# A change to a kernel

A Trainium2 kernel in Tile. Each change is traced through the code before it is run; then its result is given, and at the end why.

## The inputs

From the reference program:

~~~python
kernel_name = 'mk_adj_resnorm_d2_adj_256_a046ff'
def setup_inputs(seed: int = 0):
    np.random.seed(seed)
    _w = jnp.asarray
    def _rec_inputs():
        import jax
        import jax.numpy as jnp
        _gk = jax.random.key(seed)
        x = -0.0003929 + 0.9999 * jax.random.normal(jax.random.fold_in(_gk, 1), (16, 1024, 256), jnp.float32)
        _w = (1.0 + jnp.arange(1024, dtype=jnp.float32)) ** -0.5
        _w = _w / _w.mean()
        _pij = jnp.clip(0.03125 * _w[:, None] * _w[None, :], 0.0, 1.0)
        _a = jax.random.uniform(jax.random.fold_in(_gk, 2), (1024, 1024)) < _pij
        _a = jnp.logical_or(_a, jnp.swapaxes(_a, -1, -2))
        _a = jnp.logical_or(_a, jnp.eye(1024, dtype=bool))
        _af = _a.astype(jnp.float32)
        _af = _af * jax.random.uniform(jax.random.fold_in(_gk, 3), (1024, 1024), jnp.float32, 0.05, 1)
        adj = _af
        return x, adj
    x, adj = _rec_inputs()
    def _L0_gnn_setup():
        import jax, jax.numpy as jnp
        import numpy as np
        EPS = 1e-05
        def _batchnorm(x, gamma, beta):
            mu = jnp.mean(x, axis=0)
            var = jnp.var(x, axis=0)
            return (x - mu) * jax.lax.rsqrt(var + EPS) * gamma + beta
        key = jax.random.key(seed)
        ks = jax.random.split(key, 4)
        b, n, d, h, o = (32, 2048, 256, 512, 256)
        features = jax.random.normal(ks[0], (b, n, d), dtype=jnp.float32)
        A = jax.random.uniform(ks[1], (n, n), dtype=jnp.float32)
        lim1 = float(np.sqrt(6.0 / (d + h)))
        W1 = jax.random.uniform(ks[2], (h, d), minval=-lim1, maxval=lim1, dtype=jnp.float32)
        b1 = jnp.zeros((h,), jnp.float32)
        lim2 = float(np.sqrt(6.0 / (h + o)))
        W2 = jax.random.uniform(ks[3], (o, h), minval=-lim2, maxval=lim2, dtype=jnp.float32)
        b2 = jnp.zeros((o,), jnp.float32)
        g1 = jnp.ones((h,), jnp.float32)
        be1 = jnp.zeros((h,), jnp.float32)
        g2 = jnp.ones((o,), jnp.float32)
        be2 = jnp.zeros((o,), jnp.float32)
        return {'features': features, 'A': A, 'W1': W1, 'b1': b1, 'g1': g1, 'be1': be1, 'W2': W2, 'b2': b2, 'g2': g2, 'be2': be2}
    _L0_gnn_all = _L0_gnn_setup()
    _L0_gnn_in = {k: v for k, v in _L0_gnn_all.items() if k in ('W1', 'b1', 'g1', 'be1', 'W2', 'b2', 'g2', 'be2', )}
    del _L0_gnn_all
    def _L1_gnn_setup():
        import jax, jax.numpy as jnp
        import numpy as np
        HEADS = 4
        key = jax.random.key(seed)
        k1, k2, k3 = jax.random.split(key, 3)
        B, N, C = (16, 1024, 256)
        x = jax.random.normal(k1, (B, N, C), dtype=jnp.float32)
        para = jnp.ones((1, C, 32, 32), dtype=jnp.float32)
        adj = jax.random.normal(k2, (N, N), dtype=jnp.float32)
        kv_w = jax.random.normal(k3, (C, 2 * C), dtype=jnp.float32) * 0.02
        return {'x': x, 'para': para, 'adj': adj, 'kv_w': kv_w}
    _L1_gnn_all = _L1_gnn_setup()
    _L1_gnn_in = {k: v for k, v in _L1_gnn_all.items() if k in ('para', 'kv_w', )}
    del _L1_gnn_all
    return {
        "x": x,
        "adj": adj,
        "L0_gnn_W1": _L0_gnn_in["W1"],
        "L0_gnn_b1": _L0_gnn_in["b1"],
        "L0_gnn_g1": _L0_gnn_in["g1"],
        "L0_gnn_be1": _L0_gnn_in["be1"],
        "L0_gnn_W2": _L0_gnn_in["W2"],
        "L0_gnn_b2": _L0_gnn_in["b2"],
        "L0_gnn_g2": _L0_gnn_in["g2"],
        "L0_gnn_be2": _L0_gnn_in["be2"],
        "L1_gnn_para": _L1_gnn_in["para"],
        "L1_gnn_kv_w": _L1_gnn_in["kv_w"],
    }
~~~

## The kernel

This version passes the check below.

~~~python
from contextlib import ExitStack
import concourse.bass as bass
import concourse.tile as tile
from concourse import mybir
from concourse.bass import ts
from concourse.masks import make_identity
from concourse._compat import with_exitstack
F32 = mybir.dt.float32
AF = mybir.ActivationFunctionType
OP = mybir.AluOpType
AX = mybir.AxisListType
PSUM = bass.MemoryType.PSUM
DRAM = bass.MemoryType.DRAM
P = 128
EPS = 1e-5
HEADS = 4
@with_exitstack
def gnn_norm_attention_kernel(
    ctx: ExitStack,
    tc: tile.TileContext,
    x: bass.AP,
    adj: bass.AP,
    W1: bass.AP,
    b1: bass.AP,
    g1: bass.AP,
    be1: bass.AP,
    W2: bass.AP,
    b2: bass.AP,
    g2: bass.AP,
    be2: bass.AP,
    para: bass.AP,
    kv_w: bass.AP,
    out: bass.AP,
):
    nc = tc.nc
    B, N, C = x.shape
    H = W1.shape[0]
    NT = N // P
    CT = C // P
    HT = H // P
    FB = 512
    NH = N // FB
    HD = C // HEADS
    scale = (1.0 + 1e-6) / (HD**0.5 + 1e-6)
    const = ctx.enter_context(tc.tile_pool(name="const", bufs=1))
    dram = ctx.enter_context(tc.tile_pool(name="dram", bufs=1, space=DRAM))
    ctx.enter_context(tc.manual_schedule())
    ident = const.tile([P, P], F32, name="ident")
    make_identity(nc, ident)
    ones = const.tile([P, 1], F32, name="ones")
    nc.vector.memset(ones, 1.0)
    mhalf = const.tile([P, NT], F32, name="mhalf")
    nc.vector.memset(mhalf, -0.5)
    def rsqrt(dst, src, add):
        n = src.shape[1]
        if add:
            nc.gpsimd.tensor_scalar(dst, src, add, None, op0=OP.add)
            src = dst
        nc.gpsimd.tensor_tensor(dst, src, mhalf[:, :n], OP.pow)
    def load_vec(src, n, name):
        t = const.tile([P, n], F32, name=name)
        with nc.allow_non_contiguous_dma(reason="a few hundred numbers"):
            nc.sync.dma_start(t, src.rearrange("(c p) -> p c", p=P))
        return t
    yT_all = dram.tile([B, P, CT, N], F32, name="yT")
    yT_dram = [yT_all[b] for b in range(B)]
    s2 = const.tile([P, CT], F32, name="s2")
    t2 = const.tile([P, CT], F32, name="t2")
    with ExitStack() as l0:
        w0 = l0.enter_context(tc.tile_pool(name="w0", bufs=1))
        hp = l0.enter_context(tc.tile_pool(name="hp", bufs=12))
        W1T = w0.tile([P, CT, H], F32, name="W1T")
        W2T = w0.tile([P, HT, C], F32, name="W2T")
        st1 = w0.tile([P, HT, B * NH, 6], F32, name="st1")
        units = [(b, h) for b in range(B) for h in range(NH)]
        KEEP = 8
        h_dram = [dram.tile([P, HT, FB], F32, name=f"h{u}") for u in range(len(units) - KEEP)]
        hT = {}
        st2 = w0.tile([P, CT, B * NH, 6], F32, name="st2")
        aggT = []
        def bn_affine(st, n, g, be, bias, s, t, add_bias, name):
            mv = w0.tile([P, n, 2], F32, name=f"mv_{name}")
            for c in range(n):
                nc.vector.bn_aggr(mv[:, c, :], st[:, c].rearrange("p k s -> p (k s)"))
            mu = w0.tile([P, n], F32, name=f"mu_{name}")
            if add_bias:
                nc.vector.tensor_add(mu, mv[:, :, 0], bias)
                nc.vector.tensor_sub(mu, bias, mu)
            else:
                nc.vector.tensor_scalar_mul(mu, mv[:, :, 0], -1.0)
            var = w0.tile([P, n], F32, name=f"var_{name}")
            nc.vector.tensor_copy(var, mv[:, :, 1])
            rs = w0.tile([P, n], F32, name=f"rs_{name}")
            rsqrt(rs, var, EPS)
            nc.vector.tensor_mul(s, rs, g)
            nc.vector.tensor_mul(mu, mu, s)
            nc.vector.tensor_add(t, mu, be)
        with ExitStack() as ph1:
            ahp = ph1.enter_context(tc.tile_pool(name="ahp", bufs=1))
            xp = ph1.enter_context(tc.tile_pool(name="xp", bufs=2))
            aggp = ph1.enter_context(tc.tile_pool(name="aggp", bufs=2))
            ps = ph1.enter_context(tc.tile_pool(name="ps1", bufs=4, space=PSUM))
            adj_r = adj.rearrange("(c p) m -> p c m", p=P)
            A = []
            for i in range(0, NT, 2):
                t = hp.tile([P, 2, N], F32, tag="h", name=f"A{i}")
                nc.sync.dma_start(t, adj_r[:, i : i + 2, :])
                A += [t[:, 0, :], t[:, 1, :]]
            xts = {}
            def load_x(b):
                if b < B:
                    xts[b] = xp.tile([P, NT, C], F32, tag="x", name=f"x{b}")
                    nc.sync.dma_start(xts[b], x[b].rearrange("(c p) d -> p c d", p=P))
            w1n = xp.tile([P, HT, C], F32, tag="w1n", bufs=1, name="w1n")
            nc.sync.dma_start(w1n, W1.rearrange("(c p) d -> p c d", p=P))
            w2n = xp.tile([P, CT, H], F32, tag="w2n", bufs=1, name="w2n")
            nc.sync.dma_start(w2n, W2.rearrange("(c p) d -> p c d", p=P))
            load_x(0)
            b1t, g1t, be1t = (load_vec(v, HT, n) for v, n in ((b1, "b1t"), (g1, "g1t"), (be1, "be1t")))
            b2t, g2t, be2t = (load_vec(v, CT, n) for v, n in ((b2, "b2t"), (g2, "g2t"), (be2, "be2t")))
            load_x(1)
            deg = w0.tile([P, NT], F32, name="deg")
            diag = w0.tile([P, NT], F32, name="diag")
            scr = w0.tile([P, P], F32, name="scr")
            for i in range(NT):
                blk = A[i][:, ts(i, P)]
                nc.vector.tensor_add(blk, blk, ident)
                nc.vector.tensor_reduce(deg[:, i : i + 1], A[i], AX.X, OP.add)
                nc.vector.scalar_tensor_tensor(
                    scr, blk, 1.0, ident, op0=OP.mult, op1=OP.mult, accum_out=diag[:, i : i + 1]
                )
            for c in range(HT):
                p = ps.tile([P, FB], F32, tag="a", name="pw1")
                for k in range(CT):
                    nc.tensor.transpose(p[:, ts(k, P)], w1n[:, c, ts(k, P)], ident)
                nc.scalar.copy(W1T[:, :, ts(c, P)], p[:, :C].rearrange("p (k f) -> p k f", k=CT))
            for c in range(CT):
                p = ps.tile([P, FB], F32, tag="a", name="pw2")
                for k in range(HT):
                    nc.tensor.transpose(p[:, ts(k, P)], w2n[:, c, ts(k, P)], ident)
                nc.scalar.copy(W2T[:, :, ts(c, P)], p.rearrange("p (k f) -> p k f", k=HT))
            pd = ps.tile([P, FB], F32, tag="a", name="pd")
            for j in range(NT):
                for i in range(NT):
                    nc.tensor.matmul(
                        pd[:, j : j + 1], A[i][:, ts(j, P)], ones, start=(i == 0), stop=(i == NT - 1)
                    )
            nc.vector.tensor_add(deg, deg, pd[:, :NT])
            nc.vector.tensor_sub(deg, deg, diag)
            dinv = w0.tile([P, NT], F32, name="dinv")
            rsqrt(dinv, deg, 0.0)
            AhT = ahp.tile([P, NT, N], F32, name="AhT")
            for i in range(NT):
                nc.vector.tensor_scalar_mul(A[i], A[i], dinv[:, i : i + 1])
            for j in range(NT):
                for h in range(NH):
                    p = ps.tile([P, FB], F32, tag="a", name="pat")
                    for k in range(FB // P):
                        i = h * (FB // P) + k
                        nc.tensor.transpose(p[:, ts(k, P)], A[i][:, ts(j, P)], ident)
                    if h % 2:
                        nc.vector.tensor_scalar_mul(AhT[:, j, ts(h, FB)], p, dinv[:, j : j + 1])
                    else:
                        nc.scalar.mul(AhT[:, j, ts(h, FB)], p, dinv[:, j : j + 1])
            def aggregate(b):
                aggT.append(aggp.tile([P, CT, N], F32, tag="agg", name=f"agg{b}"))
                for c in range(CT):
                    for h in range(NH):
                        p = ps.tile([P, FB], F32, tag="a", name="pa")
                        for k in range(NT):
                            nc.tensor.matmul(
                                p,
                                xts[b][:, k, ts(c, P)],
                                AhT[:, k, ts(h, FB)],
                                start=(k == 0),
                                stop=(k == NT - 1),
                            )
                        nc.scalar.copy(aggT[b][:, c, ts(h, FB)], p)
                load_x(b + 2)
            def hidden(b, h, f):
                p = ps.tile([P, FB], F32, tag="h", name="ph")
                for k in range(CT):
                    nc.tensor.matmul(
                        p,
                        W1T[:, k, ts(f, P)],
                        aggT[b][:, k, ts(h, FB)],
                        start=(k == 0),
                        stop=(k == CT - 1),
                    )
                return p
            for b in range(B + 1):
                if b < B:
                    aggregate(b)
                if b > 0:
                    for h in range(NH):
                        u = (b - 1) * NH + h
                        hT[u] = hp.tile([P, HT, FB], F32, tag="h", name=f"hT{u}")
                        for f in range(HT):
                            p = hidden(b - 1, h, f)
                            nc.scalar.copy(hT[u][:, f, :], p)
                            nc.vector.bn_stats(st1[:, f, u, :], p)
                        if u < len(units) - KEEP:
                            nc.sync.dma_start(h_dram[u], hT.pop(u))
        s1 = w0.tile([P, HT], F32, name="s1")
        t1 = w0.tile([P, HT], F32, name="t1")
        bn_affine(st1, HT, g1t, be1t, b1t, s1, t1, True, "bn1")
        with ExitStack() as ph2:
            yp = ph2.enter_context(tc.tile_pool(name="yp", bufs=3))
            ps = ph2.enter_context(tc.tile_pool(name="ps2", bufs=4, space=PSUM))
            order = list(range(len(units) - KEEP, len(units))) + list(range(len(units) - KEEP))
            def fetch(u):
                hT[u] = hp.tile([P, HT, FB], F32, tag="h", name=f"hL{u}")
                nc.sync.dma_start(hT[u], h_dram[u])
            def first(u):
                for f in range(HT):
                    nc.scalar.activation(
                        hT[u][:, f, :], hT[u][:, f, :], AF.Relu, bias=t1[:, f : f + 1], scale=s1[:, f : f + 1]
                    )
            def second(u):
                b, h = units[u]
                y = yp.tile([P, CT, FB], F32, tag="y", name=f"y{u}")
                for c in range(CT):
                    p = ps.tile([P, FB], F32, tag="a", name="po")
                    for k in range(HT):
                        nc.tensor.matmul(
                            p, W2T[:, k, ts(c, P)], hT[u][:, k, :], start=(k == 0), stop=(k == HT - 1)
                        )
                    nc.vector.tensor_scalar(y[:, c, :], p, b2t[:, c : c + 1], None, op0=OP.add)
                    nc.vector.bn_stats(st2[:, c, b * NH + h, :], y[:, c, :])
                nc.sync.dma_start(yT_dram[b][:, :, ts(h, FB)], y)
                hT.pop(u)
            AHEAD = 4
            for u in order[KEEP : KEEP + AHEAD]:
                fetch(u)
            for k in range(len(units) + 1):
                if k < len(units):
                    first(order[k])
                if k > 0:
                    second(order[k - 1])
                    if KEEP + AHEAD + k - 1 < len(units):
                        fetch(order[KEEP + AHEAD + k - 1])
        bn_affine(st2, CT, g2t, be2t, None, s2, t2, False, "bn2")
    NP = HEADS // 2
    den_lo, den_hi = 1e-20, 1e30
    keep = ctx.enter_context(tc.tile_pool(name="keep", bufs=1))
    RD = keep.tile([P, B * NT, HEADS], F32, name="RD")
    ones32 = keep.tile([P, 32], F32, name="ones32")
    nc.vector.memset(ones32, 1.0)
    ones64 = None
    kvw = keep.tile([P, CT, 2 * C], F32, name="kvw")
    para_sb = keep.tile([P, CT, N], F32, name="para_sb")
    adj_sb = keep.tile([P, NT, N], F32, name="adj_sb")
    def load_weights():
        nc.sync.dma_start(kvw, kv_w.rearrange("(c p) f -> p c f", p=P))
        for i in range(0, NT, 2):
            nc.sync.dma_start(
                adj_sb[:, i : i + 2, :], adj[i * P : (i + 2) * P, :].rearrange("(c p) m -> p c m", p=P)
            )
        nc.sync.dma_start(para_sb, para.rearrange("o (c p) h w -> p c (o h w)", p=P))
    def ln_stats(sm, r, name):
        st = sm.tile([P, 6], F32, tag="st", name=f"st_{name}")
        nc.vector.bn_stats(st, r)
        mv = sm.tile([P, 2], F32, tag="mv", name=f"mv_{name}")
        nc.vector.bn_aggr(mv, st)
        rs = sm.tile([P, 1], F32, tag="rs", name=f"rs_{name}")
        rsqrt(rs, mv[:, 1:2], EPS)
        return mv, rs
    def ln_apply(dst, r, mv, rs):
        nc.vector.tensor_scalar(dst, r, mv[:, 0:1], rs, op0=OP.subtract, op1=OP.mult)
    def fast():
      with ExitStack() as fx:
        pool = lambda name, bufs, **k: fx.enter_context(tc.tile_pool(name=name, bufs=bufs, **k))
        ldp = pool("ldp", 3)
        x1p = pool("x1p", 21)
        x1Tp = pool("x1Tp", 1)
        crp = pool("crp", 1)
        wgp = pool("wgp", NT)
        kp = pool("kp", 2 * CT)
        qp = pool("qp", CT + 1)
        vp = pool("vp", 2)
        ep = pool("ep", 5)
        accp = pool("accp", 3)
        otp = pool("otp", 3)
        sm = pool("sm", 4)
        rp = pool("rp", 4)
        ps_s = pool("ps_s", 2, space=PSUM)
        ps_o = pool("ps_o", 1, space=PSUM)
        ps_t = pool("ps_t", 3, space=PSUM)
        yts, xrs, x1s, x1Ts, css, crows, mvs, wgs = {}, {}, {}, {}, {}, {}, {}, {}
        kTs, qTs, vs, S, E, ACC, O, OT, DT = {}, {}, {}, {}, {}, {}, {}, {}, {}
        pg = {}
        def load(b, j):
            yts[b, j] = ldp.tile([P, CT, P], F32, tag="yt", name=f"yt{b}_{j}")
            nc.sync.dma_start(yts[b, j], yT_dram[b][:, :, ts(j, P)])
            xrs[b, j] = ldp.tile([P, C], F32, tag="xr", name=f"xr{b}_{j}")
            nc.sync.dma_start(xrs[b, j], x[b, ts(j, P), :])
        def bn2(b, j):
            for c in range(CT):
                t = yts[b, j][:, c, :]
                nc.vector.tensor_scalar(t, t, s2[:, c : c + 1], t2[:, c : c + 1], op0=OP.mult, op1=OP.add)
        def begin(b):
            x1Ts[b] = x1Tp.tile([P, CT, N], F32, tag="x1T", name=f"x1T_{b}")
            css[b] = sm.tile([P, NT], F32, tag="cs", name=f"cs_{b}")
        def ln1_a(b, j):
            p = ps_t.tile([P, FB], F32, tag="t", name="py")
            for c in range(CT):
                nc.tensor.transpose(p[:, ts(c, P)], yts[b, j][:, c, :], ident)
            x1s[b, j] = x1p.tile([P, C], F32, tag="x1", name=f"x1_{b}_{j}")
            nc.vector.tensor_add(x1s[b, j], p[:, :C], xrs[b, j])
            mvs[b, j] = ln_stats(sm, x1s[b, j], f"a{b}_{j}")
        def ln1_b(b, j):
            r = x1s[b, j]
            ln_apply(r, r, *mvs.pop((b, j)))
            nc.vector.tensor_reduce(css[b][:, j : j + 1], r, AX.X, OP.add)
        def x1_t(b, j):
            p = ps_t.tile([P, FB], F32, tag="t", name="px")
            for c in range(CT):
                nc.tensor.transpose(p[:, ts(c, P)], x1s[b, j][:, ts(c, P)], ident)
            nc.scalar.copy(x1Ts[b][:, :, ts(j, P)], p[:, :C].rearrange("p (c n) -> p c n", c=CT))
        def crow(b):
            nc.vector.tensor_scalar_mul(css[b], css[b], 1.0 / C)
            crows[b] = crp.tile([P, N], F32, tag="crow", name=f"crow_{b}")
            for h in range(NH):
                p = ps_t.tile([P, FB], F32, tag="t", name="pc")
                for k in range(FB // P):
                    j = h * (FB // P) + k
                    nc.tensor.transpose(p[:, ts(k, P)], css[b][:, j : j + 1].to_broadcast([P, P]), ident)
                nc.scalar.copy(crows[b][:, ts(h, FB)], p)
        def wg_a(b, i):
            t = wgp.tile([P, N], F32, tag="wg", name=f"wg_{b}_{i}")
            wgs[b, i] = t
            nc.scalar.activation(t, crows[b], AF.Abs, bias=css[b][:, i : i + 1], scale=-1.0)
            nc.scalar.activation(t, t, AF.Tanh, scale=-0.5)
        def wg_b(b, i):
            t = wgs[b, i]
            nc.vector.scalar_tensor_tensor(t, t, 1.0, adj_sb[:, i, :], op0=OP.add, op1=OP.mult)
        def keys(b, c, h):
            if h == 0:
                kTs[b, c] = kp.tile([P, N], F32, tag="kT", name=f"kT_{b}_{c}")
            p = ps_t.tile([P, FB], F32, tag="t", name="pk")
            for k in range(CT):
                nc.tensor.matmul(
                    p, kvw[:, k, ts(c, P)], x1Ts[b][:, k, ts(h, FB)], start=(k == 0), stop=(k == CT - 1)
                )
            nc.scalar.copy(kTs[b, c][:, ts(h, FB)], p)
        def values(b, j):
            if j == 0:
                vs[b] = vp.tile([P, NT, C], F32, tag="v", name=f"v_{b}")
            p = ps_t.tile([P, FB], F32, tag="t", name="pv")
            for a in range(2):
                for k in range(CT):
                    nc.tensor.matmul(
                        p[:, ts(a, C)],
                        x1Ts[b][:, k, ts(j + a, P)],
                        kvw[:, k, C:],
                        start=(k == 0),
                        stop=(k == CT - 1),
                    )
            nc.scalar.copy(vs[b][:, j : j + 2, :], p.rearrange("p (a c) -> p a c", a=2))
        def graph(b, m):
            h, c, k = m // (CT * NT), m // NT % CT, m % NT
            if k == 0:
                pg[b] = ps_t.tile([P, FB], F32, tag="t", name="pg")
                if h == 0:
                    qTs[b, c] = qp.tile([P, N], F32, tag="qT", name=f"qT_{b}_{c}")
            nc.tensor.matmul(
                pg[b], x1s[b, k][:, ts(c, P)], wgs[b, k][:, ts(h, FB)], start=(k == 0), stop=(k == NT - 1)
            )
            if k == NT - 1:
                qs = qTs[b, c][:, ts(h, FB)]
                nc.vector.tensor_mul(qs, pg[b], para_sb[:, c, ts(h, FB)])
                nc.vector.tensor_scalar(qs, qs, 0.0, scale, op0=OP.max, op1=OP.mult)
        def step(g):
            b, s = divmod(g, NS)
            hf, pair, cp = s // (NP * NT // 2), s // (NT // 2) % NP, s % (NT // 2)
            return b, hf, pair, cp
        def scores(g):
            b, hf, pair, cp = step(g)
            for a in range(2):
                cb = 2 * cp + a
                t = ps_s.tile([P, 2, FB], F32, tag="s", name=f"s{g}_{a}")
                for h in range(2):
                    nc.tensor.matmul(
                        t[:, h, :],
                        kTs[b, pair][h * HD : (h + 1) * HD, ts(cb, P)],
                        qTs[b, pair][h * HD : (h + 1) * HD, ts(hf, FB)],
                        start=True,
                        stop=True,
                    )
                S[g, a] = t
        def exps(g):
            for a in range(2):
                E[g, a] = ep.tile([P, 2, FB], F32, tag="e", name=f"e{g}_{a}")
                nc.scalar.activation(E[g, a], S.pop((g, a)), AF.Exp)
        def sums(g):
            b, hf, pair, cp = step(g)
            if cp == 0:
                ACC[b, hf, pair] = accp.tile([P, 2, FB], F32, tag="acc", name=f"acc{g}")
                nc.vector.tensor_add(ACC[b, hf, pair], E[g, 0], E[g, 1])
            else:
                for a in range(2):
                    nc.vector.tensor_add(ACC[b, hf, pair], ACC[b, hf, pair], E[g, a])
        def attend(g):
            b, hf, pair, cp = step(g)
            if cp == 0:
                O[b, hf, pair] = ps_o.tile([P, FB], F32, tag="o", name=f"o{g}")
            for a in range(2):
                cb = 2 * cp + a
                for h in range(2):
                    nc.tensor.matmul(
                        O[b, hf, pair][h * HD : (h + 1) * HD, :],
                        vs[b][:, cb, pair * P + h * HD : pair * P + (h + 1) * HD],
                        E[g, a][:, h, :],
                        start=(cb == 0),
                        stop=(cb == NT - 1),
                    )
                E.pop((g, a))
            if cp == NT // 2 - 1:
                t = otp.tile([P, FB], F32, tag=f"ot{pair}", bufs=2 - pair, name=f"ot{g}")
                nc.scalar.copy(t, O.pop((b, hf, pair)))
                OT[b, hf, pair] = t
        def dens(b, hf):
            p = ps_t.tile([P, FB], F32, tag="t", name="pd")
            for pair in range(NP):
                acc = ACC.pop((b, hf, pair))
                for h in range(2):
                    k = 32 * (2 * pair + h)
                    nc.tensor.matmul(p[k : k + 32, :], ones32, acc[:, h, :], start=True, stop=True)
            DT[b, hf] = otp.tile([P, FB], F32, tag="dt", bufs=1, name=f"dt{b}_{hf}")
            nc.scalar.copy(DT[b, hf], p)
        R = {}
        def finish_a(b, i):
            hf, k = divmod(i, FB // P)
            p = ps_t.tile([P, FB], F32, tag="t", name="pf")
            for pair in range(NP):
                nc.tensor.transpose(p[:, ts(pair, P)], OT[b, hf, pair][:, ts(k, P)], ident)
            nc.tensor.transpose(p[:, C : C + P], DT[b, hf][:, ts(k, P)], ident)
            rd = RD[:, b * NT + i, :]
            nc.vector.reciprocal(rd, p[:, C : C + P].rearrange("p (h r) -> p h r", r=32)[:, :, 0])
            r = rp.tile([P, C], F32, tag="r", name=f"r_{b}_{i}")
            nc.vector.tensor_mul(
                r.rearrange("p (h d) -> p h d", h=HEADS),
                p[:, :C].rearrange("p (h d) -> p h d", h=HEADS),
                rd.unsqueeze(2).to_broadcast([P, HEADS, HD]),
            )
            nc.vector.tensor_add(r, r, x1s.pop((b, i)))
            R[b, i] = (r, ln_stats(sm, r, f"z{b}_{i}"))
        def finish_b(b, i):
            r, mr = R.pop((b, i))
            ln_apply(r, r, *mr)
            nc.sync.dma_start(out[b, ts(i, P), :], r)
        NS = NT // 2 * NP * NH
        at = {}
        def put(w, s, f, *a):
            at.setdefault(w * NS + s, []).append((f, a))
        for b in range(B):
            put(b - 2, 4, begin, b)
            for j in range(NT):
                put(b - 2, 3 + j, load, b, j)
                put(b - 2, 4 + j, bn2, b, j)
                put(b - 2, 5 + j, ln1_a, b, j)
                put(b - 2, 6 + j, ln1_b, b, j)
                put(b - 2, 7 + j, x1_t, b, j)
            put(b - 2, 7 + NT, crow, b)
            for i in range(NT):
                put(b - 2, 8 + NT + i, wg_a, b, i)
                put(b - 2, 8 + NT + i, wg_b, b, i)
            n = 0
            kv = [(keys, (b, c, h)) for c in range(CT) for h in range(NH)]
            kv += [(values, (b, j)) for j in range(0, NT, 2)]
            for n, (f, a) in enumerate(kv):
                put(b - 1, n * 5 // len(kv), f, *a)
            ng = CT * NH * NT
            for m in range(ng):
                put(b - 1, 6 + m * 10 // ng, graph, b, m)
            for i in range(NT):
                hf = i // (FB // P)
                s = (hf + 1) * (NS // NH)
                if i % (FB // P) == 0:
                    put(b, s, dens, b, hf)
                put(b, s + 1 + i % (FB // P), finish_a, b, i)
                put(b, s + 2 + i % (FB // P), finish_b, b, i)
        last = max(at)
        nsteps = B * NS
        load_weights_at = -2 * NS + 3
        for g in range(min(at), max(last, nsteps - 1) + 1):
            if 0 <= g + 1 < nsteps:
                scores(g + 1)
                exps(g + 1)
            if 0 <= g < nsteps:
                sums(g)
            for f, a in at.get(g, []):
                f(*a)
            if g == load_weights_at:
                load_weights()
            if 0 <= g < nsteps:
                attend(g)
    fast()
    with ExitStack() as cx:
        sm = cx.enter_context(tc.tile_pool(name="smc", bufs=1))
        psc = cx.enter_context(tc.tile_pool(name="psc", bufs=1, space=PSUM))
        flat = RD.rearrange("p a h -> p (a h)")
        mm = sm.tile([P, 4], F32, name="mm")
        nc.vector.tensor_reduce(mm[:, 0:1], flat, AX.X, OP.max)
        nc.vector.tensor_reduce(mm[:, 1:2], flat, AX.X, OP.min)
        nc.vector.tensor_scalar(mm[:, 2:3], mm[:, 0:1], 1.0 / den_lo, None, op0=OP.is_le)
        nc.vector.tensor_scalar(mm[:, 3:4], mm[:, 1:2], 1.0 / den_hi, None, op0=OP.is_ge)
        pf = psc.tile([1, 2], F32, name="pflag")
        nc.tensor.matmul(pf, ones, mm[:, 2:4], start=True, stop=True)
        fl = sm.tile([1, 2], F32, name="fl")
        nc.vector.tensor_copy(fl, pf)
        bad = sm.tile([1, 1], F32, name="bad")
        nc.vector.tensor_add(bad, fl[:, 0:1], fl[:, 1:2])
        badi = sm.tile([1, 1], mybir.dt.int32, name="badi")
        nc.vector.tensor_scalar(badi, bad, -1.0, 2.0 * P, op0=OP.mult, op1=OP.add)
        flag = nc.values_load(badi[0:1, 0:1], min_val=0, max_val=2 * P, skip_runtime_bounds_check_because="a count of up to 256")
    def general(b):
      with ExitStack() as gx:
        one = gx.enter_context(tc.tile_pool(name="one", bufs=1))
        two = gx.enter_context(tc.tile_pool(name="two", bufs=2))
        sm = gx.enter_context(tc.tile_pool(name="smg", bufs=2))
        ps_s = gx.enter_context(tc.tile_pool(name="gs", bufs=1, space=PSUM))
        ps_t = gx.enter_context(tc.tile_pool(name="gt", bufs=2, space=PSUM))
        ps_o = gx.enter_context(tc.tile_pool(name="go", bufs=1, space=PSUM))
        yt = one.tile([P, CT, N], F32, name="g_yt")
        nc.sync.dma_start(yt, yT_all[bass.ds(b, 1)].rearrange("o p c n -> p (o c) n"))
        x1 = one.tile([P, NT, C], F32, name="g_x1")
        nc.sync.dma_start(x1, x[bass.ds(b, 1)].rearrange("o (c p) d -> p (o c) d", p=P))
        x1T = one.tile([P, CT, N], F32, name="g_x1T")
        cs = one.tile([P, NT], F32, name="g_cs")
        for c in range(CT):
            nc.vector.tensor_scalar(
                yt[:, c, :], yt[:, c, :], s2[:, c : c + 1], t2[:, c : c + 1], op0=OP.mult, op1=OP.add
            )
        for j in range(NT):
            r = x1[:, j, :]
            p = ps_t.tile([P, FB], F32, tag="t", name="g_py")
            for c in range(CT):
                nc.tensor.transpose(p[:, ts(c, P)], yt[:, c, ts(j, P)], ident)
            nc.vector.tensor_add(r, p[:, :C], r)
            ln_apply(r, r, *ln_stats(sm, r, f"g{j}"))
            nc.vector.tensor_reduce(cs[:, j : j + 1], r, AX.X, OP.add)
            p = ps_t.tile([P, FB], F32, tag="t", name="g_px")
            for c in range(CT):
                nc.tensor.transpose(p[:, ts(c, P)], r[:, ts(c, P)], ident)
            nc.scalar.copy(x1T[:, :, ts(j, P)], p[:, :C].rearrange("p (c n) -> p c n", c=CT))
        nc.vector.tensor_scalar_mul(cs, cs, 1.0 / C)
        crow = one.tile([P, N], F32, name="g_crow")
        for j in range(NT):
            p = ps_t.tile([P, FB], F32, tag="t", name="g_pc")
            nc.tensor.transpose(p[:, :P], cs[:, j : j + 1].to_broadcast([P, P]), ident)
            nc.scalar.copy(crow[:, ts(j, P)], p[:, :P])
        wg = one.tile([P, NT, N], F32, name="g_wg")
        for i in range(NT):
            t = wg[:, i, :]
            nc.scalar.activation(t, crow, AF.Abs, bias=cs[:, i : i + 1], scale=-1.0)
            nc.scalar.activation(t, t, AF.Tanh, scale=-0.5)
            nc.vector.scalar_tensor_tensor(t, t, 1.0, adj_sb[:, i, :], op0=OP.add, op1=OP.mult)
        kT = one.tile([P, CT, N], F32, name="g_kT")
        qT = one.tile([P, CT, N], F32, name="g_qT")
        v = one.tile([P, NT, C], F32, name="g_v")
        for c in range(CT):
            for h in range(NH):
                p = ps_t.tile([P, FB], F32, tag="t", name="g_pk")
                for k in range(CT):
                    nc.tensor.matmul(
                        p, kvw[:, k, ts(c, P)], x1T[:, k, ts(h, FB)], start=(k == 0), stop=(k == CT - 1)
                    )
                nc.scalar.copy(kT[:, c, ts(h, FB)], p)
                p = ps_t.tile([P, FB], F32, tag="t", name="g_pg")
                for k in range(NT):
                    nc.tensor.matmul(
                        p, x1[:, k, ts(c, P)], wg[:, k, ts(h, FB)], start=(k == 0), stop=(k == NT - 1)
                    )
                qs = qT[:, c, ts(h, FB)]
                nc.vector.tensor_mul(qs, p, para_sb[:, c, ts(h, FB)])
                nc.vector.tensor_scalar(qs, qs, 0.0, scale, op0=OP.max, op1=OP.mult)
        for j in range(NT):
            p = ps_t.tile([P, FB], F32, tag="t", name="g_pv")
            for k in range(CT):
                nc.tensor.matmul(p[:, :C], x1T[:, k, ts(j, P)], kvw[:, k, C:], start=(k == 0), stop=(k == CT - 1))
            nc.scalar.copy(v[:, j, :], p[:, :C])
        for i in range(NT):
            o = ps_o.tile([P, C], F32, tag="o", name="g_o")
            den = sm.tile([P, HEADS], F32, tag="den", name="g_den")
            for h in range(HEADS):
                p0 = (h % 2) * HD
                s = ps_s.tile([P, N], F32, tag="s", name="g_s")
                for m in range(NH):
                    nc.tensor.matmul(
                        s[:, ts(m, FB)],
                        qT[p0 : p0 + HD, h // 2, ts(i, P)],
                        kT[p0 : p0 + HD, h // 2, ts(m, FB)],
                        start=True,
                        stop=True,
                    )
                nm = sm.tile([P, 1], F32, tag="nm", name="g_nm")
                nc.vector.reduce_max(nm, s, AX.X, negate=True)
                e = two.tile([P, N], F32, tag="e", name="g_e")
                nc.scalar.activation(e, s, AF.Exp, bias=nm, scale=1.0, accum_out=den[:, h : h + 1])
                et = two.tile([P, N], F32, tag="et", name="g_et")
                for m in range(NH):
                    p = ps_t.tile([P, FB], F32, tag="t", name="g_pe")
                    for k in range(FB // P):
                        nc.tensor.transpose(p[:, ts(k, P)], e[:, ts(m * (FB // P) + k, P)], ident)
                    nc.vector.tensor_copy(et[:, ts(m, FB)], p)
                for k in range(NT):
                    nc.tensor.matmul(
                        o[:, ts(h, HD)], et[:, ts(k, P)], v[:, k, ts(h, HD)], start=(k == 0), stop=(k == NT - 1)
                    )
            nc.vector.reciprocal(den, den)
            r = two.tile([P, C], F32, tag="r", name="g_r")
            for h in range(HEADS):
                nc.vector.scalar_tensor_tensor(
                    r[:, ts(h, HD)], o[:, ts(h, HD)], den[:, h : h + 1], x1[:, i, ts(h, HD)], op0=OP.mult, op1=OP.add
                )
            ln_apply(r, r, *ln_stats(sm, r, f"gz{i}"))
            nc.sync.dma_start(out[bass.ds(b, 1), ts(i, P), :].rearrange("o p c -> p (o c)"), r)
    with tc.If(flag > 0):
        with tc.For_i(0, B, 1) as b:
            general(b)
_INS = [
    "x",
    "adj",
    "L0_gnn_W1",
    "L0_gnn_b1",
    "L0_gnn_g1",
    "L0_gnn_be1",
    "L0_gnn_W2",
    "L0_gnn_b2",
    "L0_gnn_g2",
    "L0_gnn_be2",
    "L1_gnn_para",
    "L1_gnn_kv_w",
]
_OUTS = [((16, 1024, 256), "float32")]
def kernel(**inputs):
    import numpy as _np
    import concourse.bacc as _bacc
    import concourse.tile as _tile
    from concourse import mybir as _mybir
    from concourse.bass_utils import run_bass_kernel_spmd as _run
    nc = _bacc.Bacc("TRN2", target_bir_lowering=False, num_devices=1)
    arrays, args = {}, []
    for name in _INS:
        a = _np.ascontiguousarray(inputs[name])
        arrays[f"in_{name}_dram"] = a
        args.append(
            nc.dram_tensor(f"in_{name}_dram", a.shape, _mybir.dt.from_np(a.dtype), kind="ExternalInput").ap()
        )
    for i, (shape, dtype) in enumerate(_OUTS):
        dt = _mybir.dt.from_np(_np.dtype(dtype))
        args.append(nc.dram_tensor(f"out_{i}_dram", shape, dt, kind="ExternalOutput").ap())
    with _tile.TileContext(nc) as tc:
        gnn_norm_attention_kernel(tc, *args)
    r = _run(nc, [arrays], core_ids=[0])
    got = tuple(r.results[0][f"out_{i}_dram"] for i in range(len(_OUTS)))
    return got[0]
~~~

## The check

Each version is built for the chip and then run in the instruction-level simulator with its race detector on. The run must end, and the outputs must be finite and agree with the reference within bounds. A version can fail by a data race, a semaphore race, a deadlock, NaN or inf, wrong values, a read of memory that it has not written, or a refusal by the build. The simulator fills memory that was never written with NaN and refuses most reads of bytes that still belong to an earlier tile. Tile gives a tile its slot at its first write; tiles of one tag take their slots in the order in which the code first writes them, while other ready work may be reordered; a deadlock over slots is found when the kernel is built. The race detector takes semaphore waits and drains, with what follows from them, as order. Queue order serves between TensorE's matmuls and transposes, except in the row-tile case below; on another engine it does not order a compute instruction's write after an earlier compute instruction's read, whatever the distance. It also counts as data races, when nothing orders them, two engines on one PSUM bank and 32-partition quadrant, reads included; two matmuls from different row tiles of one tiling mode into one bank and quadrant; and two Pool instructions in which different Q7 cores both read or both write the same 16 partitions, the cores being counted from each operand's start partition. A wait on an engine's compute instruction covers its earlier compute instructions. Most reads of SBUF or PSUM bytes last written under another tensor's name are refused, padding included.

## Change 1, to the kernel above

~~~diff
--- before.py
+++ after.py
@@ -270,19 +270,19 @@
     def fast():
       with ExitStack() as fx:
         pool = lambda name, bufs, **k: fx.enter_context(tc.tile_pool(name=name, bufs=bufs, **k))
-        ldp = pool("ldp", 3)
-        x1p = pool("x1p", 21)
+        ldp = pool("ldp", 2)
+        x1p = pool("x1p", 20)
         x1Tp = pool("x1Tp", 1)
         crp = pool("crp", 1)
         wgp = pool("wgp", NT)
         kp = pool("kp", 2 * CT)
         qp = pool("qp", CT + 1)
         vp = pool("vp", 2)
-        ep = pool("ep", 5)
+        ep = pool("ep", 6)
         accp = pool("accp", 3)
         otp = pool("otp", 3)
         sm = pool("sm", 4)
-        rp = pool("rp", 4)
+        rp = pool("rp", 3)
         ps_s = pool("ps_s", 2, space=PSUM)
         ps_o = pool("ps_o", 1, space=PSUM)
         ps_t = pool("ps_t", 3, space=PSUM)
@@ -478,23 +478,27 @@
                 s = (hf + 1) * (NS // NH)
                 if i % (FB // P) == 0:
                     put(b, s, dens, b, hf)
-                put(b, s + 1 + i % (FB // P), finish_a, b, i)
-                put(b, s + 2 + i % (FB // P), finish_b, b, i)
-        last = max(at)
+                put(b, s + 2 + i % (FB // P), finish_a, b, i)
+                put(b, s + 3 + i % (FB // P), finish_b, b, i)
         nsteps = B * NS
         load_weights_at = -2 * NS + 3
-        for g in range(min(at), max(last, nsteps - 1) + 1):
-            if 0 <= g + 1 < nsteps:
-                scores(g + 1)
-                exps(g + 1)
-            if 0 <= g < nsteps:
-                sums(g)
-            for f, a in at.get(g, []):
-                f(*a)
-            if g == load_weights_at:
-                load_weights()
-            if 0 <= g < nsteps:
-                attend(g)
+        for g in range(min(at) // 2 * 2, max(max(at), nsteps - 1) + 1, 2):
+            both = [k for k in (g, g + 1) if 0 <= k < nsteps]
+            if 0 <= g + 2 < nsteps:
+                scores(g + 2)
+                exps(g + 2)
+            for k in (g, g + 1):
+                if k in both:
+                    sums(k)
+                for f, a in at.get(k, []):
+                    f(*a)
+                if k == load_weights_at:
+                    load_weights()
+            if 0 <= g + 3 < nsteps:
+                scores(g + 3)
+                exps(g + 3)
+            for k in both:
+                attend(k)
     fast()
     with ExitStack() as cx:
         sm = cx.enter_context(tc.tile_pool(name="smc", bufs=1))
~~~

### Trace

1. The hunks, in order.
 - Pools of `fast()`: `ldp` 3→2 (tags `yt`, `xr`, 1 KiB each per partition), `x1p` 21→20 (tag `x1`, 1 KiB), `ep` 5→6 (tag `e`, 4 KiB), `rp` 4→3 (tag `r`, 1 KiB).
 - Schedule table: `finish_a` moves from `s + 1 + i % 4` to `s + 2 + i % 4`, `finish_b` from `s + 2` to `s + 3`. These touch tags `r`, `x1`, `ot0`, `ot1`, `dt`, `t`, `st`, `mv` and `rs`. `last` is removed.
 - Main loop: two steps per trip. Order: `scores/exps(g+2)`, then `sums` and the table for `g` and `g+1`, then `scores/exps(g+3)`, then `attend(g)` and `attend(g+1)`. Tags that `scores`, `exps`, `sums` and `attend` write: `s` (2 slots of two banks), `e`, `o`, `acc`, `ot0`, `ot1`.

2. Space. The change is -2 (`yt`, `xr`) -1 (`x1`) +4 (`e`) -1 (`r`) KiB, so 0. SBUF total is unchanged. PSUM stays at 4 + 1 + 3 = 8 banks. Closed.

3. Loop coverage. NS = 4·2·2 = 16, nsteps = 256. `min(at)` is the `load` at -2·16+3 = -29; `-29 // 2 * 2` = -30. Trip g=-30 runs k=-30 (empty) and k=-29 (loads, and `load_weights` at -29). Trip g=-2 calls `scores(0)`, then the tables for -2 and -1, then `scores(1)`. Trip g=0 calls `scores(2)`, so every score is issued once. The last `finish_b` is at 15·16 + 16 + 3 + 3 = 262. The range reaches 262, an even start, so it is run. Coverage closes.

4. Does `scores(0)` in trip -2 read complete operands? `keys(0,...)` are at -16..-14 and `graph(0, m)` at -10..-1. `scores(0)` now precedes tables -2 and -1. With m = 31, step = -16 + 6 + 310//32 = -16 + 15 = -1. `scores(0)` reads `qTs[0,0][:, 0:512]`, i.e. c=0, h=0, written at m=7: -16 + 6 + 2 = -8. Pair 1 (c=1, h=0, m=15) is written at -6 and first read by `scores(4)`. The h=1 halves come from m=23 (step -3) and m=31 (step -1), and are first read by `scores(8)` and `scores(12)`. `scores(1)` needs the h=0 half only. For each later batch the same offsets hold. Closed by the m=7 figure.

5. Slots of `qT`: 3. `qTs[b,1]` is first written at m=15, step 10 of the window. The slot it needs is `qTs[b-1,0]`, last read by `scores` of step 11. That is now issued in the trip g=8, as `g + 3`, ahead of step 10. Closed.

6. Tag `e`, 6 slots. Entering trip g, E[g] and E[g+1] are live: 4. `exps(g+2)` makes 6. `exps(g+3)` is written before `attend(g)` in the code, and would be tiles 7 and 8. Question: does that close a cycle? `exps(g+3)` on ScalarE waits for TensorE's `attend(g)`, which reads E[g] and ends its life. `attend(g)` follows `scores(g+3)` on TensorE; those scores need the two `s` slots that `exps(g+2)` gives back, already issued. `attend(g)` needs vs, E[g], and the single `o` slot. The copy that frees `o` belongs to a previous trip and stands earlier on ScalarE. The table's TensorE work before `attend(g)` depends on ScalarE copies that stand before `exps(g+3)`. The wait crosses engines and ends: E[g,0] and E[g,1] serve the two new tiles. No cycle on the queues, though slots must come from an instruction later in the code.

7. Tags `yt` and `xr`, 2 slots. At step 3+j the table list holds `ln1_a(j-2)`, `bn2(j-1)`, `load(j)`, in that append order, since j rises. Before `load(j)`, tile j-2 has had its last readers (`ln1_a`: the transposes for yt, the add for xr). Live: j-1 and j, 2. Closed.

8. Tag `r`, 3 slots. `finish_b(i-1)` and `finish_a(i)` share a step and `finish_b(i-1)` is appended first. At most two are live in code order, plus an out DMA in flight. Closed.

9. Tags `ot0` (2 slots), `ot1` (1), `dt` (1), `acc` (3). For hf=0: ot0 written at attend(3), ot1 at attend(7), dens at 8, `finish_a` at 10..13. The next ot0 is attend(11), second slot; the next ot1 is attend(15), after 13; the next dt is step 16. In trip g=10, attend(11) follows tables 10 and 11 and uses the second ot0 slot. For hf=1, `finish_a` is at 18..21, next ot1 at 23, ot0 at 19 and dt at 24. Trip g=18 writes ot0 again while the hf=1 one lives, two slots. acc: `sums(8)` makes a third before `dens` at 8 frees two. Closed.

10. Tag `x1`, 20 slots. Allocation is the `nc.vector.tensor_add(x1s[b, j], p[:, :C], xrs[b, j])` of `ln1_a(b, j)` at window b-2, step 5+j. The last read is `nc.vector.tensor_add(r, r, x1s.pop((b, i)))` in `finish_a(b, i)`. Take b=2, window 0.
 - Step 8: x1[0,0..7], x1[1,0..7], x1[2,0..3] are live: 20.
 - Step 9: `ln1_a(2,4)` writes the 21st.
 - `finish_a(0,0)` is now at s+2 = 8+2 = 10, the next step. Before the change it was at 9 and appended ahead (b=0 before b=2), so the need was 20 against 21 slots.
 The new need is 21 against 20.

11. Does pairing rescue this? The table for step 9 (k=g+1 of trip 8) is issued in trip 8; step 10 belongs to trip 10. No: the write precedes the release.

12. Can another slot come free at step 9? x1[0,*] all wait on `finish_a(0,*)`, at 10..13 and 18..21. x1[1,*] still serve `graph(1, m)` and `finish_a(1,*)` at 26 or later. x1[2,0..3] are new. None is available.

13. Consequence on the queue. The blocked add is a VectorE instruction, and the add that would free its slot is a later VectorE instruction. The Trainium skill calls the VectorE queue strict FIFO, so in the code's order the first waits for the second and the second never starts. Unlike step 6, the wait is within one engine. Only a scheduler that hoists `finish_a(0,0)` past `ln1_a(2,4)` escapes. Its operands are there (OT from attends 3 and 7, DT from `dens` at 8), its `t` bank is one of the two others and `r` has room. But the body enters `tc.manual_schedule()`, whose name says that written order is kept; its definition is not printed.

14. PSUM hazards. `scores` still puts row tiles h=0 and h=1 in separate banks, and the `s` slots are protected by the `exps` reads. `attend` uses column tiles of full-K matmuls. No new sharing of a bank and quadrant arises.

15. Weighing. Values, coverage, space and bank use hold. The fault ranked first is the `x1` shortage at step 9 of batch 0: 21 tiles for 20 slots, with release later on the same engine. The `e` excess is second and resolves across engines unless allocation is in strict code order, which would make it a deadlock too. The forecast is a slot deadlock found at build; the remaining doubt is a scheduler that moves `finish_a` forward.

Verdict before the run: it deadlocks (chance of passing: 22 in 100).

### Result

The version deadlocked.

~~~text
DeadlockException: Deadlock detected!
Tile xr2_6_3479 (needed by I-3480, InstDMACopy from kernel.py::296) is waiting for a slot of tag 'xr' of pool 'ldp' (bufs=2); all of that tag's slots are held by xr2_4_3380, xr2_5_3450.
Tile x1_2_4_3466 (needed by I-3467, InstTensorTensor from kernel.py::309) is waiting for a slot of tag 'x1' of pool 'x1p' (bufs=20); all of that tag's slots are held by x1_0_0_2568, x1_0_1_2588, x1_0_2_2612, x1_0_3_2636, x1_0_4_2660, x1_0_5_2684, x1_0_6_2708, x1_0_7_2728, x1_1_0_2843, x1_1_1_2873, x1_1_2_2904, x1_1_3_2935, x1_1_4_2962, x1_1_5_2991, x1_1_6_3020, x1_1_7_3043, x1_2_0_3273, x1_2_1_3334, x1_2_2_3367, x1_2_3_3437.
Tile px_3532 (needed by I-3533, InstMatmult from kernel.py::318) is waiting for a slot of tag 't' of pool 'ps_t' (bufs=3); all of that tag's slots are held by pf_3512, pg_3424, py_3463.
If the tiles on a line above must be live at the same time, raise bufs= for their tag or give some of them another tag.
  line 658, in kernel: with _tile.TileContext(nc) as tc:
~~~

## Trying a fix

Step 10 found this fault: `x1_2_4_3466` is the 21st tile, and the 20 holders are `x1_0_0` to `x1_0_7`, `x1_1_0` to `x1_1_7` and `x1_2_0` to `x1_2_3`. The waits of `xr2_6_3479` and `px_3532` follow. This repair supplies one `x1` slot.

~~~diff
--- before.py
+++ after.py
@@ -272,5 +272,5 @@
         pool = lambda name, bufs, **k: fx.enter_context(tc.tile_pool(name=name, bufs=bufs, **k))
         ldp = pool("ldp", 2)
-        x1p = pool("x1p", 20)
+        x1p = pool("x1p", 21)
         x1Tp = pool("x1Tp", 1)
         crp = pool("crp", 1)
@@ -283,5 +283,5 @@
         otp = pool("otp", 3)
         sm = pool("sm", 4)
-        rp = pool("rp", 3)
+        rp = pool("rp", 2)
         ps_s = pool("ps_s", 2, space=PSUM)
         ps_o = pool("ps_o", 1, space=PSUM)
~~~

With 21 slots `ln1_a(2, 4)` can write at step 9, and from step 10 each `finish_a` frees a slot ahead of the next `ln1_a`. The extra 1 KiB comes from `rp`, so the SBUF total stays put. Two `r` slots suffice: `finish_a(i)` waits only for the output DMA of `i - 2`, issued a step earlier. The remaining risk is tag `e`, whose late `exps(g + 3)` waits for `attend(g)`, without a visible cycle. Chance of passing: 88 in 100.

The patched version passed the check.

The run confirms that 21 `x1` slots suffice with the later `finish_a`, and that two `r` slots do; it was not made on a chip. The patch cures the fault for the check. It keeps the pairing and the moved `finish_a`. It gives up the change's saving on `x1p` and, in `rp`, one more slot, so an `r` tile has one output DMA less of slack. The two lines were not tested apart.

## Why change 1 failed

A tile waits while all slots of its tag are held, so a release must not stand behind the write that needs it on the same engine's queue. Both sides are VectorE adds, in `ln1_a` and `finish_a`. Before the change `finish_a(0, 0)` stood at step 9, appended ahead of `ln1_a(2, 4)`, and the pool had a slot to spare: a need of 20 against 21.

On a chip. The build stops while the instructions are being ordered, so no program exists and nothing reaches a chip.

The trace in hindsight. Steps 10 to 13 decided it: 21 tiles against 20 slots, with the release one step later on the same engine.

Step 4 is false in "`keys(0,...)` are at -16..-14": `n * 5 // 8` for n = 0..3 gives 0, 0, 1, 1, so -16..-15. Its conclusion stands.

Of the two other `t` banks in step 13, `pg` had held one since step 8, so `pf` took the only free one. Step 13 also rested on the unprinted `manual_schedule`; the message fits written order, with `finish_a` not hoisted past the add.

The second-ranked `e` excess of step 6 is in the patched version too. It passed there, so that doubt closes.

To carry over. When a change cuts a tag's `bufs` or moves the last reader of its tiles later, recount the live tiles at each first write, taking the append order within a step into account. Check whether the release stands later on the same engine as the write that needs the slot, or waits through another engine for something behind that write.
